# A change to a kernel

A Trainium2 kernel in raw Bass for eight cores. Each change is traced through the code before it is run; then its result is given, and at the end why.

## The inputs

From the reference program:

~~~python
kernel_name = 'mk_prb_d1_jaxref_2048_725d24'
~~~

The reference program's inputs, by name, type and shape, before any split over the cores:

~~~text
L0_attn_x: float32 [2, 4096, 2048]
L0_attn_norm_w: float32 [2048]
L0_attn_wq: float32 [2048, 2048]
L0_attn_wk: float32 [2048, 2048]
L0_attn_wv: float32 [2048, 2048]
L0_attn_wo: float32 [2048, 2048]
L0_attn_qA: float32 [16, 2048]
L0_attn_qB: float32 [2048, 16]
L0_attn_kA: float32 [16, 2048]
L0_attn_kB: float32 [2048, 16]
L0_attn_vA: float32 [16, 2048]
L0_attn_vB: float32 [2048, 16]
L0_attn_oA: float32 [16, 2048]
L0_attn_oB: float32 [2048, 16]
L0_ffn_SU_ug: float32 [2048]
L0_ffn_SU_dp: float32 [8192]
L0_ffn_Wscale_ug: float32 [16384]
L0_ffn_Wscale_dp: float32 [2048]
L0_ffn_W_up: float32 [8192, 2048]
L0_ffn_W_gate: float32 [8192, 2048]
L0_ffn_W_down: float32 [2048, 8192]
~~~

## The kernel

This version passes the check below. Parts that the changes do not touch are left out, as marked.

~~~python
import numpy as np
import ml_dtypes
from contextlib import ExitStack
import concourse.bass as bass
import concourse.mybir as mybir
from concourse.bass_utils import run_bass_kernel_spmd
F32 = mybir.dt.float32
BF16 = mybir.dt.bfloat16
AF = mybir.ActivationFunctionType
ALU = mybir.AluOpType
BF_NP = ml_dtypes.bfloat16
D = 2048
NT = 16
NCORES = 8
NTILE = 12
NI = 128
def _popcount_mat():
    i = np.arange(128)
    a = i[:, None] & i[None, :]
    pc = np.zeros_like(a)
    v = a.copy()
    while v.any():
        pc += v & 1
        v >>= 1
    return pc
def _h128_bf16():
    return np.where(_popcount_mat() % 2 == 0, 1.0, -1.0).astype(BF_NP)
def _masks_bf16(gamma):
    NEG = np.float32(-1e30)
    a = np.arange(128)[:, None]
    j = np.arange(640)[None, :]
    std = (j >= a + 1) & (j <= a + 512)
    out = np.full((128, 3200), NEG, np.float32)
    for qt in range(5):
        m = std.copy()
        if gamma == 0 and qt < 4:
            m &= (j >= 512 - qt * 128)
        out[:, qt * 640:(qt + 1) * 640] = np.where(m, 0.0, NEG)
    return out.astype(BF_NP)
def _ropes_f32(gamma):
    half = 64
    theta = 1.0 / 10000.0 ** (np.arange(half, dtype=np.float64) / half)
    th = np.concatenate([theta, theta])[:, None]
    scale = 128.0 ** -0.25
    t = np.arange(gamma * 1024 - 512, gamma * 1024 + 1024, dtype=np.float64)[None, :]
    c = np.cos(th * t) * scale
    s = np.sin(th * t) * scale
# ... lines 48 to 52 left out
def _pack_cols(v, n):
    return np.ascontiguousarray(v.reshape(n, 128).T)
def _pack_loraA(qA, kA, vA):
    out = np.zeros((128, 16, 96), np.float32)
    for n, A in enumerate((qA, kA, vA)):
        out[:, :, 32 * n:32 * n + 16] = np.asarray(A, np.float32).T.reshape(16, 128, 16).transpose(1, 0, 2)
    return out.reshape(128, 1536)
def _pack_oA(oA):
    return np.ascontiguousarray(
        np.asarray(oA, np.float32).T.reshape(16, 128, 16).transpose(1, 0, 2).reshape(128, 256))
def _pack_loraB(qB, kB, vB, oB):
    return np.ascontiguousarray(np.concatenate(
        [np.asarray(m, np.float32).T for m in (qB, kB, vB, oB)], axis=1))
def _units():
    units, after = [], {}
    def put(i, *u):
        for x in u:
            after.setdefault(i, []).append(len(units))
            units.append(x)
# ... lines 72 to 85 left out
def _pair_ops(pairs, places, spares):
    at, made, fresh = list(range(places)), [0] * places, [True] * places
    spare = [(s, 0) for s in spares]
    ops, n, k = [], 0, 0
    while k < len(pairs):
# ... lines 91 to 95 left out
        for slot, a, b in block:
            sp, free = spare.pop(0)
            n += 1
            first = [t for t in (a, b) if fresh[t]]
            fresh[a] = fresh[b] = False
            ops.append((slot, "sub", sp, at[a], at[b], first, max(made[a], made[b], free)))
            subs.append((n, sp))
# ... lines 103 to 109 left out
def _x_plan():
    slots = [16 * g + j for g in (1, 2) for j in (3, 6, 7, 8, 9, 10, 11, 14)]
    pairs = [(a, a + (1 << s)) for s in range(4) for a in range(16) if not a >> s & 1]
    return [(slots[n // 2], a, b) for n, (a, b) in enumerate(pairs)]
# ... lines 114 to 134 left out
JSEQ = _z_plan()[1]
def build_nc():
    nc = bass.Bass("TRN2", target_bir_lowering=False)
    def din(name, shape, dt=F32):
        return nc.dram_tensor(name, shape, dt, kind="ExternalInput").ap()
# ... lines 140 to 148 left out
    out_d = nc.dram_tensor("out", [1024, D], F32, kind="ExternalOutput").ap()
    x1scr_d = nc.dram_tensor("x1scr", [128, 16384], BF16, kind="Internal").ap()
    accscr_d = nc.dram_tensor("accscr", [1024, D], F32, kind="Internal").ap()
    es = ExitStack()
    with es:
        def sb(name, shape, dt):
            return es.enter_context(nc.sbuf_tensor(name, shape, dt))[:]
        def sem(name):
            return es.enter_context(nc.semaphore(name))
        big = sb("big", [128, 65536], BF16)
        rx = sb("rx", [128, 17408], BF16)
        rw = sb("rw", [128, 16384], BF16)
        loraA_s = sb("loraA_s", [128, 1536], BF16)
        loraO_s = sb("loraO_s", [128, 256], BF16)
        h128_s = sb("h128_s", [128, 128], BF16)
        identb_s = sb("identb_s", [128, 128], BF16)
        identf_s = sb("identf_s", [128, 128], F32)
        onesf_s = sb("onesf_s", [128, 128], F32)
        vecs_s = sb("vecs_s", [128, 226], F32)
        wscup_su = sb("wscup_su", [128, 64], F32)
        sudp_n = sb("sudp_n", [128, 64], F32)
        stats_s = sb("stats", [128, 168], F32)
        smax_s = sb("smax", [128, 8], F32)
        gring = sb("gring", [128, 1536], BF16)
        zspare = sb("zspare", [128, 1024], BF16)
        pU_t = es.enter_context(nc.psum_tensor("pU", [128, 1536], F32))
        pL_t = es.enter_context(nc.psum_tensor("pL", [128, 1024], F32))
        pM_t = es.enter_context(nc.psum_tensor("pM", [128, 512], F32))
        pN_t = es.enter_context(nc.psum_tensor("pN", [128, 1024], F32))
        d_const, d_la, d_lb, d_rope, d_mask = (sem("d_const"), sem("d_la"), sem("d_lb"), sem("d_rope"),
                                               sem("d_mask"))
        d_x = [sem("d_x0"), sem("d_x1"), sem("d_x2")]
        d_w = [sem("d_w0"), sem("d_w1"), sem("d_w2"), sem("d_w3")]
        d_hx, d_lbo, d_x1st, d_x1a, d_x1b = (sem("d_hx"), sem("d_lbo"), sem("d_x1st"), sem("d_x1a"),
                                             sem("d_x1b"))
        d_xs = [sem("d_xs%d" % i) for i in range(16)]
        d_as0, d_as1, d_wsb = sem("d_as0"), sem("d_as1"), sem("d_wsb")
        d_al = [sem("d_al%d" % i) for i in range(8)]
        d_out = [sem("d_out%d" % i) for i in range(8)]
        t_tr, t_bc, t_un, t_fw = sem("t_tr"), sem("t_bc"), sem("t_un"), sem("t_fw")
        t_sc, t_pt, t_av = sem("t_sc"), sem("t_pt"), sem("t_av")
        t_s1o, t_o, t_r, t_h, t_dj, t_dw = (sem("t_s1o"), sem("t_o"), sem("t_r"), sem("t_h"), sem("t_dj"),
                                            sem("t_dw"))
        v_prep, v_su, v_bn, v_ag, v_rs, v_nm = (sem("v_prep"), sem("v_su"), sem("v_bn"), sem("v_ag"),
                                                sem("v_rs"), sem("v_nm"))
        v_qq, v_on, v_r2, v_dg, v_hev, v_tab = (sem("v_qq"), sem("v_on"), sem("v_r2"), sem("v_dg"),
                                                sem("v_hev"), sem("v_tab"))
        v_cos, v_sin, v_rope, v_fw, v_bf = (sem("v_cos"), sem("v_sin"), sem("v_rope"), sem("v_fw"),
                                            sem("v_bf"))
        v_mx, v_rc, v_nrm, v_oadd, v_z, v_pair = (sem("v_mx"), sem("v_rc"), sem("v_nrm"), sem("v_oadd"),
                                                  sem("v_z"), sem("v_pair"))
        v_de, v_dn = sem("v_de"), sem("v_dn")
        a_sd, a_sd2, a_x0, a_xn, a_s1, a_rot = (sem("a_sd"), sem("a_sd2"), sem("a_x0"), sem("a_xn"),
                                                sem("a_s1"), sem("a_rot"))
        a_vev, a_fw, a_exp, a_pt, a_ao = (sem("a_vev"), sem("a_fw"), sem("a_exp"), sem("a_pt"),
                                          sem("a_ao"))
        a_s1o, a_aff, a_g, a_zh = sem("a_s1o"), sem("a_aff"), sem("a_g"), sem("a_zh")
        block = es.enter_context(nc.Block())
        def at(byte, cols):
            return big[:, byte // 2: byte // 2 + cols]
        h_all = at(0, 24576).rearrange("p (f t) -> p f t", f=16)
        x0_all = at(98304, 16384).rearrange("p (f t) -> p f t", f=16)
        def h_tile(f, c0, w):
            return big[:, f * 1536 + c0: f * 1536 + c0 + w]
        def q_buf(g, hh, c0, w):
            return at(49152 + 16384 * (g % 2) + hh * 2048 + 2 * c0, w)
        def k_buf(g, hh, c0, w):
            return at(49152 + 16384 * (g % 2) + 4096 + hh * 3072 + 2 * c0, w)
        def v_buf(g, chunk, c0, w):
            return at(49152 + 16384 * (g % 2) + 10240 + chunk * 512 + 2 * c0, w)
        cos_s = at(81920, 3072).bitcast(F32)
        sin_s = at(88064, 3072).bitcast(F32)
        xstage = [at(65536, 4096).bitcast(F32), at(73728, 4096).bitcast(F32), rw[:, 12288:16384].bitcast(F32)]
        def ao_tile(hd, c0, w):
            if hd in (2, 3):
                return rx[:, 14336 + (hd - 2) * 1024 + c0: 14336 + (hd - 2) * 1024 + c0 + w]
            return at((94208 if hd < 2 else 90112) + hd * 2048 + 2 * c0, w)
        lbo_s = at(49152, 2048)
        s1o_s = at(53248, 1024)
        hx_s = at(55296, 4096)
        OSTAGE = ([122880, 126976] + [4096 * t for t in range(6)]
                  + [24576 + 4096 * t for t in range(6)] + [122880, 126976])
        ostage = [at(b, 2048).bitcast(F32) for b in OSTAGE]
        lb_s = rx[:, 0:2048]
        s1_s = rx[:, 2048:3584]
        def rot_buf(n):
            return rx[:, 3584 + (n % 4) * 512: 4096 + (n % 4) * 512]
        def suh(f):
            return rx[:, 5632 + f * 128: 5760 + f * 128]
        def xn_buf(i):
            return rx[:, 7680 + (i % 4) * 2048: 9728 + (i % 4) * 2048]
        masks_s = rx[:, 7680:10880]
        ebuf = [rx[:, 10880:11520], rx[:, 11520:12160]]
        atbuf = [rx[:, 12160:12800], rx[:, 12800:13440]]
        def x1_tile(f, c0, w):
            return rx[:, f * 1024 + c0: f * 1024 + c0 + w]
        wsb_s = rx[:, 0:4096].bitcast(F32)
        down_s = [rx[:, 4096 + t * 1024: 5120 + t * 1024].bitcast(F32) for t in range(8)]
        dtmp = [rx[:, 12288:13312].bitcast(F32), rx[:, 13312:14336].bitcast(F32)]
        diag = [gring[:, q * 256:(q + 1) * 256].bitcast(F32) for q in range(4)]
        def gbuf(n):
            return gring[:, (n % 3) * 512:(n % 3) * 512 + 512]
        xplace = [at(98304 + f * 2048, 1024) for f in range(16)] + [rx[:, 16384:17408], zspare]
        zplace = [at(m * 2048, 1024) for m in range(64)] + [rx[:, 16384:17408], zspare]
        def wslot(s, a, b):
            return rw[:, s * 4096 + a: s * 4096 + b]
        normw_v = vecs_s[:, 0:16]
        suug_v = vecs_s[:, 16:32]
        wscup_v = vecs_s[:, 32:96]
        wscg_v = vecs_s[:, 96:160]
        sudp_v = vecs_s[:, 160:224]
        eps_ln, eps_rms = vecs_s[:, 224:225], vecs_s[:, 225:226]
        def col(base, i, n=1):
            return stats_s[:, base + i: base + i + n]
        MV, SD, RSTD, NMR, QQ, ONEP, SD2, RS2, BN = 0, 24, 36, 48, 60, 72, 84, 96, 108
        def bank(b, lo=0, hi=512):
            if b < 3:
                return pU_t[:, b * 512 + lo: b * 512 + hi]
            if b < 5:
                return pL_t[:, (b - 3) * 512 + lo: (b - 3) * 512 + hi]
            if b == 5:
                return pM_t[:, lo:hi]
            return pN_t[:, (b - 6) * 512 + lo: (b - 6) * 512 + hi]
        lnp = [pL_t[:].bitcast(BF16), pN_t[:].bitcast(BF16)]
# ... lines 273 to 275 left out
        U, AFTER = _units()
        NU = len(U)
        IDX = {u: n for n, u in enumerate(U)}
        CNT, seen = {}, {"s1": 0, "qk": 0, "v": 0}
        for u in U:
            kd = "qk" if u[0] in "qk" else u[0]
            CNT[u] = seen[kd]
            seen[kd] += 1
        NU0 = NU - 112
        FWAFTER = {IDX[u]: fs for u, fs in (
            (("k", 0, 0, 2), (0, 1, 2)), (("k", 0, 1, 2), (3, 4, 5)), (("v", 0, 4, 0), (6, 7, 8)),
            (("v", 0, 5, 0), (9, 10, 11)), (("q", 0, 0, 1), (12, 13)), (("q", 0, 1, 1), (14, 15)))}
        def unit_tile(u):
            kind, g, a, b = u
            if kind == "k":
                return k_buf(g, a, b * 512, 512), b * 512
            return q_buf(g, a, b * 512, 512), 512 + b * 512
        def item(i):
            return i // 16, i % 16 // 8, i % 8
        def qk_need(i):
            g, hh, qt = item(i)
            us = [("q", g, hh, qt // 4)] + [("k", g, hh, s) for s in range(qt // 4, (qt * 128 + 639) // 512 + 1)]
            return max(CNT[u] for u in us) + 1
        def v_need(i):
            g, hh, qt = item(i)
            return max(2 * CNT["v", g, c // 2, 0] + c % 2 + 1 for c in range(qt, qt + 5))
        WL = [(kind, g) for g in range(8) for kind in "kvq"]
        WL += [("o", c) for c in range(8)]
        WL += [(kind, m) for m in range(32) for kind in "ug"]
        WL += [("d", c) for c in range(32)]
        WN = {w: n for n, w in enumerate(WL)}
        WSRC = {"q": wqT_d, "k": wkT_d, "v": wvT_d, "o": woT_d, "u": wupT_d, "g": wgT_d, "d": wdT_d}
        def consumed(w):
            kind, g = w
            if kind == "k":
                return t_un, IDX["k", g, 1, 2] + 1
            if kind == "v":
                return t_un, IDX["v", g, 5, 0] + 1
            if kind == "q":
                return t_un, IDX["q", g, 1, 1] + 1
            if kind == "o":
                return t_o, (8, 16, 40, 48)[g // 2]
            if kind == "u":
                return t_r, 8 * g + 7
            if kind == "g":
                return t_r, 8 * g + 8
            if g % 8 == 7:
                return t_dw, g + 1
            return t_dj, g // 8 * 7 + g % 8 + 1
        XOPS, XAT, XMADE = _pair_ops(_x_plan(), 16, [16, 17])
        ZOPS, ZAT, ZMADE = _pair_ops(_z_plan()[0], 64, [64, 65])
        LASTO = {(NU + n) % 3: n for n in range(45, 48)}
        def prog_sync(sy):
# ... lines 329 to 334 left out
            for i in range(1, NTILE):
# ... lines 336 to 339 left out
                if i == 2:
                    sy.dma_start(out=cos_s, in_=ropes_d[:, 0:1536]).then_inc(d_rope, 16)
                    sy.dma_start(out=sin_s, in_=ropes_d[:, 1536:3072]).then_inc(d_rope, 16)
            sy.wait_ge(t_tr, NTILE)
            sy.dma_start(out=masks_s, in_=masks_d).then_inc(d_mask, 16)
            for f in range(16):
# ... lines 346 to 348 left out
            for n in range(14):
                if n == 2:
                    sy.wait_ge(t_un, NU)
                t, c0 = n % 8, n // 8 * 1024
                sy.dma_start(out=ostage[n], in_=xs_d[512 + t * 128:640 + t * 128, c0:c0 + 1024]).then_inc(d_xs[n], 16)
            sy.wait_ge(t_av, NI)
            for f in range(14):
# ... lines 356 to 363 left out
            for t in range(8):
                if t == 7:
                    sy.wait_ge(t_o, 48)
                    for f in (14, 15):
                        sy.dma_start(out=x1_tile(f, 0, 1024),
                                     in_=x1scr_d[:, f * 1024:(f + 1) * 1024]).then_inc(d_x1b, 16)
                sy.wait_ge(v_oadd, 41 + t)
                sy.dma_start(out=accscr_d[t * 128:(t + 1) * 128, 1024:2048], in_=ostage[8 + t]).then_inc(d_as1, 16)
            sy.wait_ge(t_r, 256)
            sy.wait_ge(d_as1, 128)
            sy.dma_start(out=wsb_s, in_=wsd_d).then_inc(d_wsb, 16)
            for cc in range(4):
                for t in range(8):
                    if cc >= 1:
                        sy.wait_ge(d_out[t], 16 * cc)
                    sy.dma_start(out=down_s[t], in_=accscr_d[t * 128:(t + 1) * 128, cc * 512:(cc + 1) * 512]
                                 ).then_inc(d_al[t], 16)
                for t in range(8):
                    sy.wait_ge(v_dn, 8 * cc + t + 1)
                    sy.dma_start(out=out_d[t * 128:(t + 1) * 128, cc * 512:(cc + 1) * 512], in_=down_s[t]
                                 ).then_inc(d_out[t], 16)
            for t in range(8):
                sy.wait_ge(d_out[t], 64)
        def prog_gpsimd(gp):
            gp.dma_start(out=loraA_s, in_=loraA_d).then_inc(d_la, 16)
            gp.dma_start(out=loraO_s, in_=loraO_d).then_inc(d_la, 16)
            for n in range(3):
                gp.dma_start(out=lb_s[32 * n:32 * n + 16, :],
                             in_=loraB_d[:, n * 2048:(n + 1) * 2048]).then_inc(d_lb, 16)
            for n, w in enumerate(WL):
                kind, g = w
                if n == 0:
                    gp.wait_ge(d_x[0], 16)
                if n == 1:
                    gp.wait_ge(d_x[1], 32)
                if n == 2:
                    gp.wait_ge(d_x[0], 48)
                if n == 3:
                    gp.wait_ge(a_xn, NTILE)
                if n >= 4:
                    free, cnt = consumed(WL[n - 4])
                    gp.wait_ge(free, cnt)
                width = 3584 if kind == "o" else 4096
                gp.dma_start(out=wslot(n % 4, 0, width),
                             in_=WSRC[kind][g * 128:(g + 1) * 128, :]).then_inc(d_w[n % 4], 16)
                if w == ("o", 3):
                    gp.wait_ge(t_av, 112)
                    gp.dma_start(out=lbo_s[0:16, :], in_=loraB_d[:, 6144:8192]).then_inc(d_lbo, 16)
                    gp.dma_start(out=hx_s, in_=woX_d).then_inc(d_hx, 16)
        def prog_tensor(t):
            def weights(w):
                n = WN[w]
                t.wait_ge(d_w[n % 4], 16 * (n // 4 + 1))
                return n % 4
            def bank_free(n):
# ... lines 419 to 424 left out
                if u[0] == "s1":
                    t.wait_ge(a_s1, CNT[u] + 1)
                elif u[0] == "v":
                    t.wait_ge(a_vev, 2 * CNT[u] + 2)
                else:
                    t.wait_ge(v_cos, CNT[u] + 1)
            def unit(n, part, parts):
                u = U[n]
                kind, g, a, b = u
                bk = n % 3
                if part == 0:
                    bank_free(n)
                if kind == "s1":
                    t.wait_ge(d_la, 32)
                    t.wait_ge(v_hev, 8 * a + 8)
                    for f in range(16):
                        mm = t.matmul(bank(bk)[0:96, :], loraA_s[:, f * 96:(f + 1) * 96],
                                      h_tile(f, a * 512, 512), start=(f == 0), stop=(f == 15))
                    mm.then_inc(t_un, 1)
                    return
                s = WN[kind, g] % 4
                if part == 0:
                    weights((kind, g))
                    t.wait_ge(v_hev, 8 * (b + (kind == "q")) + 8 if kind != "v" else 4 * a + 4)
                if kind == "v":
                    lo, hi = 34 * part // parts, 34 * (part + 1) // parts
                    for e in range(lo, hi):
                        half, f = e // 17, e % 17
                        chunk = 2 * a + half
                        dst = bank(bk, half * 256, half * 256 + 256)
                        if f < 16:
                            t.matmul(dst, h_tile(f, chunk * 128, 128), wslot(s, f * 256, f * 256 + 256),
                                     start=(f == 0), stop=False)
                            continue
                        if half == 0:
                            t.wait_ge(d_lb, 48)
                            t.wait_ge(a_s1, chunk // 4 + 1)
                        mm = t.matmul(dst, s1_s[64:80, chunk * 128:chunk * 128 + 128],
                                      lb_s[64:80, g * 256:(g + 1) * 256], start=False, stop=True)
                        if half == 1:
                            mm.then_inc(t_un, 1)
                    return
                hc = b * 512 + (512 if kind == "q" else 0)
                lo, hi = 17 * part // parts, 17 * (part + 1) // parts
                for f in range(lo, hi):
                    if f < 16:
                        t.matmul(bank(bk), wslot(s, f * 256 + a * 128, f * 256 + a * 128 + 128),
                                 h_tile(f, hc, 512), start=(f == 0), stop=False)
                        continue
                    t.wait_ge(d_lb, 48)
                    t.wait_ge(a_s1, hc // 512 + 1)
                    r = 0 if kind == "q" else 32
                    hd = 2 * g + a
                    t.matmul(bank(bk), lb_s[r:r + 16, hd * 128:(hd + 1) * 128], s1_s[r:r + 16, hc:hc + 512],
                             start=False, stop=True).then_inc(t_un, 1)
            def scores(i):
                g, hh, qt = item(i)
                t.wait_ge(v_rope, qk_need(i))
                if i >= 1:
                    t.wait_ge(a_exp, i)
                else:
                    t.wait_ge(a_fw, 8)
                q = q_buf(g, hh, qt * 128, 128)
                t.matmul(pS[:, 0:512], q, k_buf(g, hh, qt * 128, 512), start=True, stop=True)
                t.matmul(pS[:, 512:640], q, k_buf(g, hh, qt * 128 + 512, 128),
                         start=True, stop=True).then_inc(t_sc, 1)
            def turn(i):
                t.wait_ge(v_nrm, i + 1)
                if i >= 1:
                    t.wait_ge(a_pt, i)
                else:
                    t.wait_ge(v_tab, 6)
                for c in range(5):
                    tr = t.transpose(pT[:, c * 128:(c + 1) * 128], ebuf[i % 2][:, c * 128:(c + 1) * 128],
                                     identb_s)
                tr.then_inc(t_pt, 1)
            def values(i):
                g, hh, qt = item(i)
# ... lines 503 to 509 left out
                for c in range(5):
                    mm = t.matmul(bank(6 + j % 2, lo, lo + 128), v_buf(g, qt + c, hh * 128, 128),
                                  atbuf[i % 2][:, c * 128:(c + 1) * 128], start=(c == 0), stop=(c == 4))
                mm.then_inc(t_av, 1)
            def out_heads(n, part, parts):
                c, tt = (0 if n < 16 else 2) + n % 16 // 8, n % 8
                bk = (NU + n) % 3
                if part == 0:
                    bank_free(NU + n)
# ... lines 519 to 522 left out
                lo, hi = 14 * part // parts, 14 * (part + 1) // parts
                for hd in range(lo, hi):
                    s = WN["o", 2 * c + hd // 7] % 4
                    mm = t.matmul(bank(bk), ao_tile(hd, tt * 128, 128),
                                  wslot(s, hd % 7 * 512, hd % 7 * 512 + 512),
                                  start=(hd == 0), stop=(n < 16 and hd == 13))
                    if n < 16 and hd == 13:
                        mm.then_inc(t_o, 1)
            def out_rest(n, c, tt, first):
                bk = (NU + n) % 3
                for hd in range(2):
                    t.matmul(bank(bk), ao_tile(14 + hd, tt * 128, 128),
                             hx_s[:, hd * 2048 + c * 512: hd * 2048 + c * 512 + 512],
                             start=(first and hd == 0), stop=False)
                t.matmul(bank(bk), s1o_s[0:16, tt * 128:(tt + 1) * 128], lbo_s[0:16, c * 512:(c + 1) * 512],
                         start=False, stop=True).then_inc(t_o, 1)
            def out_lora(half, lo, hi):
                dst = bank(6 if half == 0 else 3)[0:16, :]
                for hd in range(lo, hi):
                    mm = t.matmul(dst, loraO_s[:, hd * 16:(hd + 1) * 16], ao_tile(hd, half * 512, 512),
                                  start=(hd == 0), stop=(hd == 15))
                if hi == 16:
                    mm.then_inc(t_s1o, 1)
            t.wait_ge(d_const, 80)
            for i in range(NTILE):
# ... lines 548 to 552 left out
                for f in range(16):
                    tr = t.transpose(lnp[i % 2][:, f * 128:(f + 1) * 128], xn_buf(i)[:, f * 128:(f + 1) * 128],
                                     identb_s)
                tr.then_inc(t_tr, 1)
                if i % 4 == 3:
                    if i > 3:
                        t.wait_ge(v_tab, 2 * (i // 4))
                    for q in range(4):
                        t.wait_ge(v_dg, i - 3 + q + 1)
                        mm = t.matmul(bank(5, q * 128, q * 128 + 128), onesf_s, diag[q], start=True, stop=True)
                    mm.then_inc(t_bc, 1)
                for n in AFTER.get(i, []):
                    unit(n, 0, 1)
                    for f in FWAFTER.get(n, ()):
# ... lines 567 to 574 left out
                        for half in range(2):
                            mm = t.matmul(wide[f % 2][:, half * 512:half * 512 + 512], suh(f),
                                          xplace[f][:, half * 512:half * 512 + 512], start=True, stop=True)
                        mm.then_inc(t_fw, 1)
            for k in range(16, 144):
                i = k - 16
                scores(i)
                if k < 128:
                    unit(NU0 + k - 16, 0, 3)
                else:
                    out_heads(k - 128, 0, 3)
                if i >= 2:
                    values(i - 2)
                if k < 128:
                    unit(NU0 + k - 16, 1, 3)
                else:
                    out_heads(k - 128, 1, 3)
                if i >= 1:
                    turn(i - 1)
                if k < 128:
                    unit(NU0 + k - 16, 2, 3)
                else:
                    out_heads(k - 128, 2, 3)
            t.wait_ge(a_ao, 31)
# ... lines 599 to 607 left out
            for tt in range(8):
# ... lines 609 to 612 left out
                for c in range(2):
                    n = 16 + 2 * tt + c
                    bank_free(NU + n)
                    out_rest(n, c, tt, True)
            for n in range(32, 48):
                out_heads(n, 0, 1)
                out_rest(n, 2 + (n - 32) // 8, n % 8, False)
            def had(m):
                t.wait_ge(v_z, 2 * m + 2)
                if m >= 1:
                    t.wait_ge(a_zh, m)
                for half in range(2):
                    mm = t.matmul(bank(6 + half), h128_s, zplace[m][:, half * 512:half * 512 + 512],
                                  start=True, stop=True)
                mm.then_inc(t_h, 1)
            for m in range(64):
                for half in range(2):
                    for kd, kind in enumerate("ug"):
                        r = 4 * m + 2 * half + kd
                        s = weights((kind, m // 2))
                        if r < 3:
                            t.wait_ge(v_oadd, LASTO[r] + 1)
# ... lines 635 to 638 left out
                        for f in range(16):
# ... lines 640 to 644 left out
                            mm = t.matmul(bank(r % 6), wslot(s, c0, c0 + 128), x1_tile(f, half * 512, 512),
                                          start=(f == 0), stop=(f == 15))
                        mm.then_inc(t_r, 1)
                if m >= 1:
                    had(m - 1)
            had(63)
            t.wait_ge(a_g, 128)
            for cc in range(4):
                for sl in range(6):
                    s = weights(("d", cc * 8 + sl))
                    for jj in range(8):
# ... lines 656 to 658 left out
                        for tt in range(8):
# ... lines 660 to 663 left out
                            mm = t.matmul(bank(tt), zplace[ZAT[j]][:, tt * 128:(tt + 1) * 128],
                                          wslot(s, jj * 512, jj * 512 + 512),
                                          start=(sl == 0 and jj == 0), stop=False)
                    mm.then_inc(t_dj, 1)
                for tt in range(8):
                    for sl in (6, 7):
                        s = weights(("d", cc * 8 + sl))
                        for jj in range(8):
# ... lines 672 to 677 left out
                            if tt == 7 and sl == 6 and jj == 7:
                                mm.then_inc(t_dj, 1)
                    mm.then_inc(t_dw, 1)
        def prog_vector(v):
            v.wait_ge(d_const, 80)
            v.tensor_scalar(sudp_n, sudp_v, float(1.0 / np.sqrt(8192.0)), None, op0=ALU.mult).then_inc(v_prep, 1)
            for f in range(16):
                v.tensor_scalar(suh(f), h128_s, suug_v[:, f:f + 1], None, op0=ALU.mult).then_inc(v_su, 1)
            v.wait_ge(v_prep, 1)
            v.tensor_mul(wscup_su, wscup_v, sudp_n).then_inc(v_prep, 1)
            def unit_out(u):
# ... lines 689 to 698 left out
                v.wait_ge(a_rot, 2 * n + 2)
                v.tensor_mul(dst, bank(IDX[u] % 3), cos_s[:, tc:tc + 512]).then_inc(v_cos, 1)
                v.tensor_mul(rot_buf(n), rot_buf(n), sin_s[:, tc:tc + 512]).then_inc(v_sin, 1)
                v.wait_ge(v_cos, n + 1)
                v.wait_ge(v_sin, n + 1)
                v.tensor_add(dst, dst, rot_buf(n)).then_inc(v_rope, 1)
            def tables(s):
                v.wait_ge(d_rope, 32)
                v.wait_ge(t_bc, s + 1)
                for tab in (cos_s, sin_s):
                    c = tab[:, s * 512:(s + 1) * 512]
                    v.tensor_mul(c, c, bank(5)).then_inc(v_tab, 1)
            def h_out(i):
                v.wait_ge(t_tr, i + 1)
                src = lnp[i % 2].rearrange("p (f t) -> p f t", f=16)
                for half in range(2):
                    f0 = 8 * half
                    if half == 1 and i >= 4:
                        v.wait_ge(a_x0, 2 * (i - 4) + 1)
                    v.tensor_tensor(h_all[:, f0:f0 + 8, i * 128:(i + 1) * 128], src[:, f0:f0 + 8, :],
                                    normw_v[:, f0:f0 + 8].unsqueeze(2).to_broadcast([128, 8, 128]),
                                    op=ALU.mult).then_inc(v_hev, 1)
            for i in range(NTILE + 1):
# ... lines 722 to 733 left out
                if i < NTILE:
# ... lines 735 to 740 left out
                    v.tensor_scalar(col(QQ, i), col(MV, 2 * i + 1), col(RSTD, i), col(RSTD, i),
                                    op0=ALU.mult, op1=ALU.mult).then_inc(v_qq, 1)
                    v.tensor_scalar(col(ONEP, i), col(RSTD, i), 1.0, None, op0=ALU.add).then_inc(v_on, 1)
                    if i % 4 == 3:
                        s = i // 4
# ... lines 746 to 750 left out
                        for q in range(4):
                            v.tensor_scalar(diag[q], identf_s, col(RS2, 4 * s + q), None,
                                            op0=ALU.mult).then_inc(v_dg, 1)
                if i >= 4 and i % 4 == 0:
                    tables(i // 4 - 1)
                for n in AFTER.get(i - 1, []):
                    unit_out(U[n])
                    for f in FWAFTER.get(n, ()):
                        if f % 2 == 1:
                            v.wait_ge(t_fw, f + 1)
                            v.tensor_scalar(xplace[f], wide[1], float(1.0 / np.sqrt(2048.0)), None,
                                            op0=ALU.mult).then_inc(v_fw, 1)
            for k in range(16, 145):
# ... lines 764 to 775 left out
                if k >= 129:
# ... lines 777 to 780 left out
                    v.wait_ge(t_o, n + 1)
                    dst = ostage[tt][:, c * 512:(c + 1) * 512]
                    v.tensor_add(dst, dst, bank((NU + n) % 3)).then_inc(v_oadd, 1)
                if i < NI:
                    v.wait_ge(a_exp, i + 1)
                    v.reciprocal(smax_s[:, 4 + i % 2: 5 + i % 2], smax_s[:, 2 + i % 2: 3 + i % 2]).then_inc(v_rc, 1)
                    v.wait_ge(v_rc, i + 1)
                    v.tensor_scalar(ebuf[i % 2], ebuf[i % 2], smax_s[:, 4 + i % 2: 5 + i % 2], None,
                                    op0=ALU.mult).then_inc(v_nrm, 1)
                for slot, op, o, x, y, first, done in XOPS:
                    if slot != k:
                        continue
                    for f in first:
                        v.wait_ge(v_fw if f % 2 else a_fw, f // 2 + 1)
                    if done:
                        v.wait_ge(v_bf, done)
                    if op == "sub":
                        v.tensor_sub(xplace[o], xplace[x], xplace[y]).then_inc(v_bf, 1)
                    else:
                        v.tensor_add(xplace[o], xplace[x], xplace[y]).then_inc(v_bf, 1)
            for n in range(16, 48):
                if n < 32:
                    c, tt = n % 2, (n - 16) // 2
                    v.wait_ge(v_oadd, c * 8 + tt + 1)
                    dst = ostage[tt][:, c * 512:(c + 1) * 512]
                else:
                    c, tt = (n - 32) // 8, n % 8
                    if c == 0:
                        v.wait_ge(a_aff, 8 + tt + 1)
                    dst = ostage[8 + tt][:, c * 512:(c + 1) * 512]
                v.wait_ge(t_o, n + 1)
                v.tensor_add(dst, dst, bank((NU + n) % 3)).then_inc(v_oadd, 1)
            def pair(op, o, x, y, first, done):
                for m in first:
                    v.wait_ge(a_zh, m + 1)
                if done:
                    v.wait_ge(v_pair, done)
                if op == "sub":
                    v.tensor_sub(zplace[o], zplace[x], zplace[y]).then_inc(v_pair, 1)
                else:
                    v.tensor_add(zplace[o], zplace[x], zplace[y]).then_inc(v_pair, 1)
            v.wait_ge(v_prep, 2)
            v.wait_ge(d_as0, 128)
            v.wait_ge(d_as1, 128)
            for m in range(64):
                for half in range(2):
                    n = 2 * m + half
                    v.wait_ge(t_r, 2 * n + 1)
                    v.wait_ge(a_g, n + 1)
                    v.scalar_tensor_tensor(zplace[m][:, half * 512:half * 512 + 512], bank(2 * n % 6),
                                           wscup_su[:, m:m + 1], gbuf(n), op0=ALU.mult,
                                           op1=ALU.mult).then_inc(v_z, 1)
                for slot, op, o, x, y, first, done in ZOPS:
                    if slot == m:
                        pair(op, o, x, y, first, done)
            for slot, op, o, x, y, first, done in ZOPS:
                if slot == 64:
                    pair(op, o, x, y, first, done)
            v.wait_ge(d_wsb, 16)
            for cc in range(4):
                for tt in range(8):
                    n = 8 * cc + tt
                    v.wait_ge(t_dw, n + 1)
                    if n >= 2:
                        v.wait_ge(v_dn, n - 1)
                    v.tensor_mul(dtmp[n % 2], bank(tt), wsb_s[:, cc * 512:(cc + 1) * 512]).then_inc(v_de, 1)
                    v.wait_ge(v_de, n + 1)
                    v.wait_ge(d_al[tt], 16 * (cc + 1))
                    v.tensor_add(down_s[tt], down_s[tt], dtmp[n % 2]).then_inc(v_dn, 1)
        def prog_scalar(s):
            s.wait_ge(d_const, 80)
            def unit_out(u):
                n, bk = CNT[u], IDX[u] % 3
                s.wait_ge(t_un, IDX[u] + 1)
                if u[0] == "s1":
                    s.mul(s1_s[0:96, u[2] * 512:(u[2] + 1) * 512], bank(bk)[0:96, :], 1.0 / 16.0).then_inc(a_s1, 1)
                elif u[0] == "v":
                    if n % 6 == 0 and u[1] >= 2:
                        s.wait_ge(t_av, 16 * (u[1] - 1))
                    for half in range(2):
                        chunk = 2 * u[2] + half
                        s.wait_ge(v_r2, chunk // 4 + 1)
                        s.activation(v_buf(u[1], chunk, 0, 256), bank(bk, half * 256, half * 256 + 256), AF.Copy,
                                     scale=col(RS2, chunk)).then_inc(a_vev, 1)
                else:
                    if n >= 4:
                        s.wait_ge(v_rope, n - 3)
                    r = rot_buf(n)
                    s.copy(r[0:64, :], bank(bk)[64:128, :]).then_inc(a_rot, 1)
                    s.copy(r[64:128, :], bank(bk)[0:64, :]).then_inc(a_rot, 1)
            def affine(n):
                t = 4 + n % 8
                s.wait_ge(d_xs[n], 16)
                s.wait_ge(v_on, t + 1)
                s.activation(ostage[n], ostage[n], AF.Identity, bias=col(NMR, t),
                             scale=col(ONEP, t)).then_inc(a_aff, 1)
            def turned(i):
                s.wait_ge(t_pt, i + 1)
                if i >= 2:
                    s.wait_ge(t_av, i - 1)
                s.copy(atbuf[i % 2], pT).then_inc(a_pt, 1)
            def heads_out(j):
                s.wait_ge(t_av, 4 * j + 4)
                if j == 8:
                    s.wait_ge(d_x1st, 256)
                s.copy(ao_tile(j // 2, j % 2 * 512, 512), bank(6 + j % 2)).then_inc(a_ao, 1)
            for i in range(NTILE + 1):
                if i < NTILE:
                    s.wait_ge(v_ag, i + 1)
                    s.activation(col(SD, i), col(MV, 2 * i + 1), AF.Sqrt, bias=eps_ln).then_inc(a_sd, 1)
                if i >= 5:
                    s.wait_ge(t_tr, i)
                    src = lnp[(i - 1) % 2].rearrange("p (f t) -> p f t", f=16)
                    s.copy(x0_all[:, 8:16, (i - 5) * 128:(i - 4) * 128], src[:, 8:16, :]).then_inc(a_x0, 1)
                    s.wait_ge(v_hev, 2 * i - 1)
                    s.copy(x0_all[:, 0:8, (i - 5) * 128:(i - 4) * 128], src[:, 0:8, :]).then_inc(a_x0, 1)
                if i < NTILE:
                    if i % 4 == 3:
                        s.wait_ge(v_qq, i + 1)
                        s.activation(col(SD2, i - 3, 4), col(QQ, i - 3, 4), AF.Sqrt, bias=eps_rms).then_inc(a_sd2, 1)
                    s.wait_ge(v_nm, i + 1)
                    s.wait_ge(d_x[i % 3], 16 * (i // 3 + 1))
                    if i >= 4:
                        s.wait_ge(t_tr, i - 3)
                    s.activation(xn_buf(i), xstage[i % 3], AF.Identity, bias=col(NMR, i),
                                 scale=col(RSTD, i)).then_inc(a_xn, 1)
                for n in AFTER.get(i - 1, []):
                    unit_out(U[n])
                    for f in FWAFTER.get(n, ()):
                        if f % 2 == 0:
                            s.wait_ge(t_fw, f + 1)
                            s.mul(xplace[f], wide[0], float(1.0 / np.sqrt(2048.0))).then_inc(a_fw, 1)
            for k in range(16, 145):
                i = k - 16
                if 17 <= k <= 128:
                    unit_out(U[NU0 + k - 17])
                if i < NI:
                    s.wait_ge(v_mx, i + 1)
                    if i >= 2:
                        s.wait_ge(t_pt, i - 1)
                        s.wait_ge(v_rc, i - 1)
                    s.activation(ebuf[i % 2], pS, AF.Exp, bias=smax_s[:, i % 2: i % 2 + 1], scale=-1.0,
                                 accum_out=smax_s[:, 2 + i % 2: 3 + i % 2]).then_inc(a_exp, 1)
                if i >= 1:
                    turned(i - 1)
                if i >= 2 and (i - 2) % 4 == 3:
                    heads_out((i - 2) // 4)
                if 128 <= k < 142:
                    affine(k - 128)
            s.wait_ge(t_s1o, 1)
            s.mul(s1o_s[0:16, 0:512], bank(6)[0:16, :], 1.0 / 16.0).then_inc(a_s1o, 1)
            heads_out(31)
            s.wait_ge(t_s1o, 2)
            s.mul(s1o_s[0:16, 512:1024], bank(3)[0:16, :], 1.0 / 16.0).then_inc(a_s1o, 1)
            affine(14)
            affine(15)
            def zh(m):
                s.wait_ge(t_h, m + 1)
                s.copy(zplace[m], pN_t[:]).then_inc(a_zh, 1)
            for m in range(64):
                for half in range(2):
                    n = 2 * m + half
                    s.wait_ge(t_r, 2 * n + 2)
                    if n >= 3:
                        s.wait_ge(v_z, n - 2)
                    s.activation(gbuf(n), bank((2 * n + 1) % 6), AF.Silu,
                                 scale=wscg_v[:, m:m + 1]).then_inc(a_g, 1)
                if m >= 1:
# ... lines 949 to 957 left out
def _tile_proj(wT, ng, gw):
    d_in, n_out = wT.shape
    nc_ = d_in // 128
    return np.ascontiguousarray(
        wT.reshape(nc_, 128, ng, gw).transpose(2, 1, 0, 3).reshape(ng * 128, nc_ * gw))
def _tile_out(woT):
    w = woT.reshape(16, 128, 4, 512)
    lo = w[:14].reshape(2, 7, 128, 4, 512).transpose(3, 0, 2, 1, 4).reshape(8 * 128, 7 * 512)
    hi = w[14:].transpose(1, 0, 2, 3).reshape(128, 2 * 2048)
    return np.ascontiguousarray(lo), np.ascontiguousarray(hi)
def _tile_down(wT):
    arr = wT.reshape(64, 128, 4, 512)[JSEQ]
    return np.ascontiguousarray(
        arr.reshape(8, 8, 128, 4, 512).transpose(3, 0, 2, 1, 4).reshape(32 * 128, 8 * 512))
def make_in_maps(inputs):
# ... lines 973 to 993 left out
    wsd = np.ascontiguousarray(np.broadcast_to(
        np.asarray(inputs["L0_ffn_Wscale_dp"], np.float32)[None, :], (128, 2048)))
    h128 = _h128_bf16()
    identb = np.eye(128, dtype=BF_NP)
# ... lines 998 to 1015 left out
def kernel(**inputs):
    in_maps = make_in_maps(inputs)
    nc = build_nc()
    res = run_bass_kernel_spmd(nc, in_maps, core_ids=list(range(NCORES)))
    outs = [np.asarray(res.results[c]["out"], np.float32) for c in range(NCORES)]
    return np.stack([np.concatenate(outs[:4], axis=0),
                     np.concatenate(outs[4:], axis=0)])
~~~

## The check

Each version is built for the chip and then run in the instruction-level simulator with its race detector on. The run must end, and the outputs must be finite and agree with the reference within bounds. A version can fail by a data race, a semaphore race, a deadlock, NaN or inf, wrong values, a read of memory that it has not written, or a refusal by the build. The simulator fills memory that was never written with NaN and refuses most reads of bytes that still belong to an earlier tile.

## Change 1, to the kernel above

~~~diff
--- before.py
+++ after.py
@@ -171,6 +171,7 @@
         smax_s = sb("smax", [128, 8], F32)
         gring = sb("gring", [128, 1536], BF16)
         zspare = sb("zspare", [128, 1024], BF16)
+        s1x = sb("s1x", [128, 512], BF16)
         pU_t = es.enter_context(nc.psum_tensor("pU", [128, 1536], F32))
         pL_t = es.enter_context(nc.psum_tensor("pL", [128, 1024], F32))
         pM_t = es.enter_context(nc.psum_tensor("pM", [128, 512], F32))
@@ -202,7 +203,9 @@
                                                 sem("a_s1"), sem("a_rot"))
         a_vev, a_fw, a_exp, a_pt, a_ao = (sem("a_vev"), sem("a_fw"), sem("a_exp"), sem("a_pt"),
                                           sem("a_ao"))
+        a_s1p = sem("a_s1p")
         a_s1o, a_aff, a_g, a_zh = sem("a_s1o"), sem("a_aff"), sem("a_g"), sem("a_zh")
+        g_z = sem("g_z")
         block = es.enter_context(nc.Block())
         def at(byte, cols):
             return big[:, byte // 2: byte // 2 + cols]
@@ -230,7 +233,9 @@
                   + [24576 + 4096 * t for t in range(6)] + [122880, 126976])
         ostage = [at(b, 2048).bitcast(F32) for b in OSTAGE]
         lb_s = rx[:, 0:2048]
-        s1_s = rx[:, 2048:3584]
+        s1_k = [rx[:, 2048 + n * 512: 2560 + n * 512] for n in range(3)]
+        s1_v = [rx[:, 13440:13952], s1x, gring[:, 1024:1536]]
+        s1_q = [None, gring[:, 0:512], gring[:, 512:1024]]
         def rot_buf(n):
             return rx[:, 3584 + (n % 4) * 512: 4096 + (n % 4) * 512]
         def suh(f):
@@ -245,7 +250,7 @@
         wsb_s = rx[:, 0:4096].bitcast(F32)
         down_s = [rx[:, 4096 + t * 1024: 5120 + t * 1024].bitcast(F32) for t in range(8)]
         dtmp = [rx[:, 12288:13312].bitcast(F32), rx[:, 13312:14336].bitcast(F32)]
-        diag = [gring[:, q * 256:(q + 1) * 256].bitcast(F32) for q in range(4)]
+        diag = [zspare[:, q * 256:(q + 1) * 256].bitcast(F32) for q in range(4)]
         def gbuf(n):
             return gring[:, (n % 3) * 512:(n % 3) * 512 + 512]
         xplace = [at(98304 + f * 2048, 1024) for f in range(16)] + [rx[:, 16384:17408], zspare]
@@ -385,6 +390,10 @@
             for t in range(8):
                 sy.wait_ge(d_out[t], 64)
         def prog_gpsimd(gp):
+            gp.memset(lb_s, 0.0).then_inc(g_z, 1)
+            for x in s1_k + s1_v + s1_q[1:]:
+                gp.memset(x, 0.0).then_inc(g_z, 1)
+            gp.wait_ge(g_z, 9)
             gp.dma_start(out=loraA_s, in_=loraA_d).then_inc(d_la, 16)
             gp.dma_start(out=loraO_s, in_=loraO_d).then_inc(d_la, 16)
             for n in range(3):
@@ -459,8 +468,9 @@
                         if half == 0:
                             t.wait_ge(d_lb, 48)
                             t.wait_ge(a_s1, chunk // 4 + 1)
-                        mm = t.matmul(dst, s1_s[64:80, chunk * 128:chunk * 128 + 128],
-                                      lb_s[64:80, g * 256:(g + 1) * 256], start=False, stop=True)
+                        c0 = chunk % 4 * 128
+                        mm = t.matmul(dst, s1_v[chunk // 4][:, c0:c0 + 128], lb_s[:, g * 256:(g + 1) * 256],
+                                      start=False, stop=True)
                         if half == 1:
                             mm.then_inc(t_un, 1)
                     return
@@ -473,9 +483,9 @@
                         continue
                     t.wait_ge(d_lb, 48)
                     t.wait_ge(a_s1, hc // 512 + 1)
-                    r = 0 if kind == "q" else 32
                     hd = 2 * g + a
-                    t.matmul(bank(bk), lb_s[r:r + 16, hd * 128:(hd + 1) * 128], s1_s[r:r + 16, hc:hc + 512],
+                    t.matmul(bank(bk), lb_s[:, hd * 128:(hd + 1) * 128],
+                             (s1_q if kind == "q" else s1_k)[hc // 512],
                              start=False, stop=True).then_inc(t_un, 1)
             def scores(i):
                 g, hh, qt = item(i)
@@ -853,7 +863,13 @@
                 n, bk = CNT[u], IDX[u] % 3
                 s.wait_ge(t_un, IDX[u] + 1)
                 if u[0] == "s1":
-                    s.mul(s1_s[0:96, u[2] * 512:(u[2] + 1) * 512], bank(bk)[0:96, :], 1.0 / 16.0).then_inc(a_s1, 1)
+                    s.wait_ge(g_z, 9)
+                    sg = u[2]
+                    if sg >= 1:
+                        s.mul(s1_q[sg][0:16, :], bank(bk)[0:16, :], 1.0 / 16.0).then_inc(a_s1p, 1)
+                    s.mul(s1_v[sg][64:80, :], bank(bk)[64:80, :], 1.0 / 16.0).then_inc(a_s1p, 1)
+                    s.wait_ge(a_s1p, (1, 3, 5)[sg])
+                    s.mul(s1_k[sg][32:48, :], bank(bk)[32:48, :], 1.0 / 16.0).then_inc(a_s1, 1)
                 elif u[0] == "v":
                     if n % 6 == 0 and u[1] >= 2:
                         s.wait_ge(t_av, 16 * (u[1] - 1))
~~~

### Trace

1. Hunks in order.
 - `s1x`: a new SBUF tensor, [128, 512] BF16, 1024 bytes per partition.
 - `a_s1p` and `g_z`: new semaphores.
 - `s1_s` (rx 2048:3584) becomes three lists. `s1_k` is rx 2048:3584 in thirds. `s1_v` is rx 13440:13952, `s1x` and gring 1024:1536. `s1_q` is None, gring 0:512 and gring 512:1024.
 - `diag` moves from gring to zspare.
 - gpsimd gains nine memsets and `gp.wait_ge(g_z, 9)` before its first DMA.
 - The v LoRA matmul and the q/k LoRA matmul go from 16 contracted rows to all 128.
 - The scalar s1 evacuation splits into two or three `s.mul`, with `a_s1p` and a wait on `g_z`.

2. Space. In bytes per partition: big 131072, rx 34816, rw 32768, loraA 3072, loraO 512, h128 256, identb 256, identf 512, onesf 512, vecs 904, wscup_su 256, sudp_n 256, stats 672, smax 32, gring 3072, zspare 2048. The sum is 211016. With `s1x` it is 212040, and padding vecs to 928 gives 212064. The Trainium skill's SBUF page gives about 208 KiB usable, or 212992. It fits with roughly 900 bytes spare.

3. Counts. `g_z`: one for lb_s, three k, three v and two q (`s1_q[1:]`) make 9, matching both waits. `a_s1p`: segment 0 gives 1, segment 1 gives 2 more (3), segment 2 gives 2 more (5), matching `(1, 3, 5)[sg]`. The final mul on `s1_k` carries `a_s1`, so `a_s1 >= sg+1` also follows the partial writes. The counts agree.

4. Indices and operands. For q, `hc = b*512+512`, so `hc // 512` is 1 or 2 and never the None entry. For k it is 0, 1 or 2. For v, `chunk // 4` runs 0 to 2 and `chunk % 4 * 128` stays under 512. Both matmul operands span 128 partitions. The memsets target SBUF only, so GpSimd touches no PSUM. The evacuations start at partitions 0, 32 and 64. All legal.

5. Does the 128-row contraction give the same product? lb_s holds q rows at 0:16, k rows at 32:48 and v rows at 64:80, with zeros elsewhere, provided the memset precedes the DMAs; `gp.wait_ge(g_z, 9)` closes that. The sum is then right only if each s1 buffer is zero outside its own 16 rows. That condition must hold for every buffer until its last matmul.

6. `diag` in zspare. It is written at i = 3, 7 and 11, and read by the `onesf_s` matmuls. The other early user is `xplace[17]`, a butterfly spare, with the first printed slot 16+3 = 19. Before that, the vector engine runs `tables(2)` at i = 12, with `t.wait_ge(t_bc, 3)` in the form `v.wait_ge(t_bc, s + 1)`. The last diag read is finished first. Closed.

7. gring. Without diag there, `s1_q` and `s1_v[2]` own it until `gbuf(n)` is written by the scalar Silu, which waits on `t_r`, behind all the projection matmuls on the tensor queue. MATMULs complete in program order by the tensor engine page of the Trainium skill. Closed.

8. `s1_v[0]` is rx 13440:13952. Who else uses these columns? atbuf ends at 13440 and `ao_tile` for heads 2 and 3 starts at 14336, so the attention phase leaves the gap free. But `xn_buf(i)` is `rx[:, 7680 + (i % 4) * 2048 : ...]`:
 - i = 0: 7680:9728
 - i = 1: 9728:11776
 - i = 2: 11776:13824
 - i = 3: 13824:15872

 So `xn_buf(2)` covers 13440:13824 of `s1_v[0]`, and `xn_buf(3)` covers the other 128 columns, 13824:13952. The overlap recurs at i = 6, 7, 10 and 11.

9. Is the memset of `s1_v[0]` ordered before the scalar write at i = 2? The scalar write is `s.activation(xn_buf(i), ...)`. Its waits are `v_nm >= 3`, `d_x[2] >= 16`, and, only from i = 4, `t_tr`. The wait on `g_z` is inside `unit_out` for an s1 unit. No s1 unit can come earlier: its matmul needs `v_hev >= 8*a+8`, which is at least 8, two per tile, so four tiles, while `h_out` of tile 3 follows `xn_buf(3)`.

10. Could the order come indirectly? From gpsimd the only signals after the memsets are `g_z`, `d_la`, `d_lb` and `d_w`. In the printed code `d_la`, `d_lb` and `d_w` are waited on by the tensor engine inside units, none of which can run before tile 3. The statistics chain leading to `v_nm` starts from `d_x`, not from gpsimd. Part of prog_sync and part of the vector loop are left out, but `g_z` is new and the diff adds no wait to either. So on the printed lines, the full-partition GpSimd memset of rx 13440:13952 and the ScalarE write of `xn_buf(2)` have no order between them. The engines run independent streams, so this is a write-write race.

11. Later accesses of the same bytes. If segment 0 is evacuated into rows 64:80 before i = 6, the scalar write of `xn_buf(6)` waits only for `t_tr >= 3`, which says nothing about v matmuls reading `s1_v[0]`. The placement of the s1 unit is in `_units`, partly left out, so that instance stays conditional.

12. Values. Even with a lucky memset timing, `xn_buf(2)` and its successors fill all 128 partitions with normalised x after the zeros are gone. Rows 0:16 and 32:48 of `s1_v[0]` then multiply the q and k rows of lb_s, and v for chunks 0 to 3 gets foreign terms. No second memset restores the zeros. The values would be finite and wrong, a fault that would be met at the end of the run.

13. Other buffers: `s1_k` sits at rx 2048:3584, between lb_s (ending at 2048) and rot_buf (from 3584), and `s1x` is private. Neither has an early neighbour in conflict.

14. Weighing. The overlap of `s1_v[0]` with `xn_buf(2)` and `xn_buf(3)` holds on every schedule. Its first effect is the unordered pair of memset and scalar activation at tile 2, which a race detector meets well before any output is compared. Wrong values come second. The forecast is a data race.

Verdict before the run: it fails with a data race (chance of passing: 3 in 100).

### Result

The version failed with a data race.

~~~text
RaceCondition: Single-core race (core 0)
WRITE(rx) without proper synchronization with prior op WRITE(rx) which is Pool instruction #9, but this WRITE is only synchronized with Pool instructions through #4.
Prior Instruction I-323 :  PL Memset out=[dt.bfloat16@rx_set+13440:[[17408, 128], [1, 512]]] mode=Const constant=0  update:S[g_z]++1
Current Instruction I-18235 : ACT Activation out=[dt.bfloat16@rx_set+11776:[[17408, 128], [1, 2048]]] in=[dt.float32@rw_set+6144:[[8192, 128], [1, 2048]], dt.float32@stats_set+50:[[168, 128], [1, 1]], dt.float32@stats_set+38:[[168, 128], [1, 1]], 0] func=ActivationFunctionType.Identity  update:S[a_xn]++1
~~~

## Trying a fix

Steps 8 to 10 found this: I-323 zeroes `s1_v[0]` at rx 13440, and I-18235 writes `xn_buf(2)` from 11776, synchronized only through Pool #4, not #9. Rows must stay zero, so step 12 requires relocation: 15872:16384 early, then a copy before `ao_tile(3, 512, 512)`.

~~~diff
--- before.py
+++ after.py
@@ -235,5 +235,6 @@
         lb_s = rx[:, 0:2048]
         s1_k = [rx[:, 2048 + n * 512: 2560 + n * 512] for n in range(3)]
-        s1_v = [rx[:, 13440:13952], s1x, gring[:, 1024:1536]]
+        s1_v = [rx[:, 15872:16384], s1x, gring[:, 1024:1536]]
+        s1_va = rx[:, 13440:13952]
         s1_q = [None, gring[:, 0:512], gring[:, 512:1024]]
         def rot_buf(n):
@@ -470,5 +471,9 @@
                             t.wait_ge(a_s1, chunk // 4 + 1)
                         c0 = chunk % 4 * 128
-                        mm = t.matmul(dst, s1_v[chunk // 4][:, c0:c0 + 128], lb_s[:, g * 256:(g + 1) * 256],
+                        sv = s1_v[chunk // 4]
+                        if g >= 1 and chunk < 4:
+                            t.wait_ge(a_s1p, 6)
+                            sv = s1_va
+                        mm = t.matmul(dst, sv[:, c0:c0 + 128], lb_s[:, g * 256:(g + 1) * 256],
                                       start=False, stop=True)
                         if half == 1:
@@ -927,4 +932,5 @@
                             s.wait_ge(t_fw, f + 1)
                             s.mul(xplace[f], wide[0], float(1.0 / np.sqrt(2048.0))).then_inc(a_fw, 1)
+            s.copy(s1_va, s1_v[0]).then_inc(a_s1p, 1)
             for k in range(16, 145):
                 i = k - 16
~~~

All `xn_buf` slots end at 15872. The copy follows `t_tr` 12 and carries the zeros; its increment makes `a_s1p` 6. Units of g at least 1 read it before `t_av` 32, which orders the overwrite by `ao_tile(3, 512, 512)`. The loads of `x1_tile(13)` follow `t_av` 128. No SBUF is added. The remaining risks are a left-out use of these columns and a second fault hidden by the first; both look small. Chance of passing: 86 in 100.

The patched version passed the check.

The run confirms the patched version in the simulator only; it was not run on a chip. The patch cures the fault and keeps the change, at the cost of one ScalarE copy and a tensor wait. "All `xn_buf` slots end at 15872" is false as written: only `xn_buf(3)`'s does, but none reaches past it, which is what the patch needs. "Units of g at least 1 read it before `t_av` 32" holds for g = 1; g = 7 reads later. That does no harm: those units read `s1_va` at 13440:13952, while `ao_tile(3, 512, 512)` overwrites 15872:16384. Those columns are read only by the v units of g = 0, which stand before every `t_av` increment on the tensor queue, and by the copy, whose `a_s1p` increment the v units of g = 1 wait for on that queue before `t_av` 32. The `x1_tile(13)` claim rests on left-out lines.

## Why change 1 failed

Memory that two names share needs an order between every two accesses of the same bytes of which at least one is a write, whichever name each uses; the Trainium skill's overview says that engines synchronise only through semaphores. In the printed code the scalar's only `g_z` wait sits in the s1 evacuation, too late for tile 2. In the kernel before the change nothing else was live in those columns then; `s1_s` sat at 2048:3584.

A chip would be harmed too: even if the memset lands early, the activations at tiles 2 and 3 fill the zeroed rows before any s1 evacuation (code; not run).

The trace in hindsight. The forecast was right. Steps 8 and 9 decided it.

Step 10 is false in "the only signals after the memsets are `g_z`, `d_la`, `d_lb` and `d_w`": `d_lbo` and `d_hx` follow as well, though only after `t_av` reaches 112. Its "inside units" is too narrow as well: `weights` also waits for `d_w` in the up, gate and down loops, long after tile 3. The conclusion stands, and the message settles that step's doubt about left-out waits.

Step 5 asks too much in "right only if each s1 buffer is zero outside its own 16 rows": where `lb_s` is zero the s1 rows need only be finite, so the zeros matter in the 16-row blocks of the other two projections. Step 6 writes `t.wait_ge(t_bc, 3)`; that wait is on the vector engine, as its `v.wait_ge(t_bc, s + 1)` shows. Step 11 rested on the left-out `_units`. It is also false in "waits only for `t_tr >= 3`": at i = 6 the scalar engine has already passed `s.wait_ge(t_tr, i)`, so the write of `xn_buf(6)` follows tile 5's transposes and every v matmul that stands before them on the tensor queue. Step 12's wrong values were not run; the patched version does not have that overlap.

To carry over. When a new buffer is carved out of a gap in a shared tensor, compare its columns with every alias of that tensor, including all slots of rings live in earlier phases, and find what orders each of its accesses, the initial memset included, against theirs. Check as well that no alias overwrites its contents while they are still needed.
